# Forward pass of a graph neural network over destination-sorted edges

A Trainium2 kernel in raw Bass, and a series of changes to it. Each change is traced through the code, then its result is given.

The 206250 edges form 1612 tiles of 128, and a step table built on the chip pairs tiles with 128-node blocks in 1660 steps, run as 83 loop bodies of 20. In each of six passes Pool copies source indices into the four quarters of `IDX` and gathers node rows from a DRAM table into the ten slots of `G`. The vector engine builds a one-hot matrix in `D`, the tensor engine multiplies it with the gathered rows (in the second pass with the edge rows in `HE`) into PSUM, and the vector engine adds the sum into the step's node block. Between passes the normalisations and dense products run mostly over chunks of four blocks, shared by the scalar, tensor and vector engines. Explicit semaphores order the engines, among them `slots_free`, `staged`, `gathered` and `table_out`.

## The inputs

The reference program's inputs, by name, type and shape:

~~~text
x: float32 [6250, 128]
src: int32 [206250]
dst: int32 [206250]
edge_attr_128: float32 [206250, 128]
edge_attr_2: float32 [206250, 2]
edge_weight: float32 [206250]
L1_gnn_mW1: float32 [258, 128]
L1_gnn_mb1: float32 [128]
L1_gnn_mW2: float32 [128, 128]
L1_gnn_mb2: float32 [128]
L1_gnn_uW1: float32 [256, 128]
L1_gnn_ub1: float32 [128]
L1_gnn_uW2: float32 [128, 128]
L1_gnn_ub2: float32 [128]
L1_gnn_gamma: float32 [128]
L1_gnn_beta: float32 [128]
L2_gnn_weight: float32 [128, 128]
L2_gnn_bias: float32 [128]
L3_gnn_W1: float32 [3, 128, 128]
L3_gnn_b1: float32 [3, 128]
L3_gnn_g1: float32 [3, 128]
L3_gnn_be1: float32 [3, 128]
L3_gnn_W2: float32 [3, 128, 128]
L3_gnn_b2: float32 [3, 128]
L3_gnn_g2: float32 [3, 128]
L3_gnn_be2: float32 [3, 128]
~~~

## The kernel

This version passes the check below.

~~~python
from contextlib import ExitStack
import concourse.bass as bass
from concourse import mybir
FP32 = mybir.dt.float32
I32 = mybir.dt.int32
ALU = mybir.AluOpType
ACT = mybir.ActivationFunctionType
ENG = mybir.EngineType
NODES = 6250
EDGES = 206250
F = 128
P = 128
BLOCKS = -(-NODES // P)
LAST = NODES - (BLOCKS - 1) * P
TILES = -(-EDGES // P)
TAIL = EDGES - (TILES - 1) * P
STEPS = TILES + BLOCKS - 1
SG = -(-STEPS // P)
TROWS = SG * P
U = 20
QUARTER = U // 4
BODIES = STEPS // U
SLOTS = 10
STAGED = 1 + 4 * BODIES
EPS = 1e-5
FAR = 1 << 20
LAYERS = 3
CHUNK = 4
CHUNKS = BLOCKS // CHUNK
C1 = CHUNKS + 1
assert BODIES * U == STEPS and CHUNKS * CHUNK + 1 == BLOCKS and CHUNKS % 2 == 0 and TROWS >= TILES
def build_gnn(nc, x, src, dst, weight, attr128, attr2T, mW1, mb1, mW2, mb2, uW1, ub1, uW2, ub2, gamma, beta,
              W2g, bias2g, L3W1T, L3b1, L3g1, L3be1, L3W2T, L3b2, L3g2, L3be2, out):
    ctx = ExitStack()
    with ctx:
        def sb(name, shape, dt=FP32):
            return ctx.enter_context(nc.sbuf_tensor(name, shape, dt))
        def sem(name):
            return ctx.enter_context(nc.semaphore(name))
        src_rows = nc.dram_tensor("src_rows", (TROWS, P), I32).ap()
        dst_rows = nc.dram_tensor("dst_rows", (TROWS, P), I32).ap()
        w_rows = nc.dram_tensor("w_rows", (TROWS, P), FP32).ap()
        step_tab = nc.dram_tensor("step_tab", (2, TROWS), I32).ap()
        body_tab = nc.dram_tensor("body_tab", (2, BODIES, 32), I32).ap()
        blk_row, start_row = body_tab[0], body_tab[1]
        tables = [nc.dram_tensor(f"table{k}", (NODES, F), FP32).ap() for k in range(2)]
        X = sb("X", [P, BLOCKS, F])
        H = sb("H", [P, BLOCKS, F])
        HT = sb("HT", [P, BLOCKS * P])
        ACC = sb("ACC", [P, BLOCKS, 2 * F + 1])
        T1 = sb("T1", [P, BLOCKS, F])
        T2 = sb("T2", [P, BLOCKS * F])
        G = T2[:, 0:SLOTS * F].rearrange("p (s f) -> p s f", f=F)
        HE0 = SLOTS * F
        HE = T2[:, HE0:HE0 + SLOTS * (2 * F + 1)].rearrange("p (s f) -> p s f", f=2 * F + 1)
        D0 = HE0 + SLOTS * (2 * F + 1)
        D = T2[:, D0:D0 + 4 * P].rearrange("p (s f) -> p s f", f=P)
        DT = T2[:, D0 + 4 * P:D0 + 6 * P].rearrange("p (s f) -> p s f", f=P)
        A2 = T2[0:2, D0 + 6 * P:D0 + 6 * P + SLOTS * P].rearrange("p (s f) -> p s f", f=P)
        assert D0 + 6 * P + SLOTS * P <= BLOCKS * F
        SRC = sb("SRC", [P, TROWS + U], mybir.dt.uint16)
        REL = sb("REL", [P, TROWS])
        WT = sb("WT", [P, TROWS])
        IDX = sb("IDX", [P, 4, QUARTER], I32)
        ident = sb("ident", [P, P])
        iota = sb("iota", [P, P])
        iotai = T1[:, 1, :].bitcast(I32)
        ones = sb("ones", [P, P])
        epsc = sb("epsc", [P, 1])
        mW1s = sb("mW1s", [P, 2 * F])
        mWcs = sb("mWcs", [2, F])
        mW2s = sb("mW2s", [P, F])
        uW1s = sb("uW1s", [P, 2, F])
        uW2s = sb("uW2s", [P, F])
        Wgs = sb("Wgs", [P, F])
        lw1 = sb("lw1", [P, F])
        lw2 = sb("lw2", [P, F])
        bc = {}
        for n in ("mb1", "mb2", "ub2", "gamma", "beta", "bias2g", "g2", "be2"):
            bc[n] = sb("bc_" + n, [P, F])
        ub1c = sb("ub1c", [P, 1])
        g1c = sb("g1c", [P, 1])
        be1c = sb("be1c", [P, 1])
        b1r = sb("b1r", [1, F])
        b2r = sb("b2r", [1, F])
        thr = sb("thr", [P, BLOCKS - 1])
        thrb = sb("thrb", [P, BLOCKS - 1])
        dlasti = sb("dlasti", [P, SG], I32)
        dlast = sb("dlast", [P, SG])
        svec = sb("svec", [P, SG])
        sveci = sb("sveci", [P, SG], I32)
        bs = sb("bs", [P, SG])
        b128 = sb("b128", [P, SG])
        ts = sb("ts", [P, SG])
        es = sb("es", [P, SG])
        tsi = sb("tsi", [P, SG], I32)
        bsi = sb("bsi", [P, SG], I32)
        esi = sb("esi", [P, SG], I32)
        fill = T1[:, 0, :].bitcast(I32)
        ST = sb("ST", [P, BLOCKS, 6])
        MV = sb("MV", [P, BLOCKS, 2])
        rstd = sb("rstd", [P, BLOCKS])
        nmr = sb("nmr", [P, BLOCKS])
        rcnt = sb("rcnt", [P, BLOCKS])
        cn = sb("cn", [P, BLOCKS])
        RS = HT[:, 0:SG * P].bitcast(I32).rearrange("p (g c) -> p g c", c=P)
        RD = HT[:, SG * P:2 * SG * P].bitcast(I32).rearrange("p (g c) -> p g c", c=P)
        RW = HT[:, 2 * SG * P:3 * SG * P].rearrange("p (g c) -> p g c", c=P)
        RELF = T2[:, 0:SG * P].rearrange("p (g c) -> p g c", c=P)
        cmp = T2[:, 2 * SG * P:2 * SG * P + SG * (BLOCKS - 1)].rearrange("p (g b) -> p g b", b=BLOCKS - 1)
        SRCF = T2[:, SG * P:2 * SG * P].rearrange("p (g c) -> p g c", c=P)
        PS = [ctx.enter_context(nc.psum_tensor(f"ps{k}", [P, 512], FP32)) for k in range(8)]
        waits_passed = sem("waits_passed")
        fill_ready, consts, ident_zero = sem("fill_ready"), sem("consts"), sem("ident_zero")
        x_in, weights_in, layer_in = sem("x_in"), sem("weights_in"), sem("layer_weights_in")
        rows_in, tail_in, dlast_in = sem("edge_rows_in"), sem("tail_rows_in"), sem("dlast_in")
        cmp_ready, tau_ready, steps_ready = sem("cmp_ready"), sem("tau_ready"), sem("steps_ready")
        step_rows_out, regs_in = sem("step_rows_out"), sem("step_regs_in")
        rows_gathered, rel_ready = sem("step_rows_gathered"), sem("rel_rows_ready")
        turned, turn_copied = sem("step_rows_turned"), sem("step_table_copied")
        table_out = sem("gather_table_stored")
        staged, slots_free = sem("indices_staged"), sem("slots_free")
        onehot_ready, sum_ready, acc_ready = sem("onehot_ready"), sem("step_sum_ready"), sem("acc_initialised")
        pass_done = sem("pass_done")
        dt_ps, dt_sb, pre_ps = sem("onehotT_in_psum"), sem("onehotT_in_sbuf"), sem("edge_pre_in_psum")
        hid_ready, relu_done = sem("edge_hidden_ready"), sem("edge_relu_done")
        stats_done, aggr_done, std_ready, norm_ready = sem("stats_done"), sem("aggr_done"), sem("std_ready"), sem("norm_ready")
        h_ready, link_done, part_done = sem("h_ready"), sem("vector_link"), sem("vector_part_done")
        hT_ps, hT_sb = sem("hT_in_psum"), sem("hT_in_sbuf")
        p_ps, p_sb, q_sb = sem("pq_in_psum"), sem("p_in_sbuf"), sem("q_in_sbuf")
        s_ready, sT_ps, sT_sb = sem("mean_hidden_ready"), sem("mean_hiddenT_in_psum"), sem("mean_hiddenT_in_sbuf")
        agg_ps, agg_sb, aT_ps, aT_sb = sem("agg_in_psum"), sem("agg_in_sbuf"), sem("aggT_in_psum"), sem("aggT_in_sbuf")
        u_ps, u_sb, o_ps, o_sb = sem("updT_in_psum"), sem("updT_in_sbuf"), sem("upd_in_psum"), sem("upd_in_sbuf")
        sup_ps, sup_sb = sem("support_in_psum"), sem("support_in_sbuf")
        oT_ps, oT_sb, z_ps, z_sb = sem("outT_in_psum"), sem("outT_in_sbuf"), sem("z_in_psum"), sem("z_in_sbuf")
        zn_ready, zT_ps, zT_sb = sem("z_normed"), sem("zT_in_psum"), sem("zT_in_sbuf")
        y_ps, y_sb, yn_ready, gelu_done = sem("y_in_psum"), sem("y_in_sbuf"), sem("y_normed"), sem("layer_out_ready")
        layer_used, out_ready, out_stored = sem("layer_weights_used"), sem("out_ready"), sem("out_stored")
        gathered = [sem(f"gathered{k}") for k in range(SLOTS)]
        attr_in = [sem(f"attr_in{k}") for k in range(SLOTS)]
        copied = (hT_sb, p_sb, q_sb, sT_sb, agg_sb, aT_sb, u_sb, o_sb, sup_sb, oT_sb, z_sb, zT_sb, y_sb)
        def chunks(eng, body):
            with eng.Fori(0, CHUNKS // 2) as i:
                body(i * 2, CHUNK, 0)
                body(i * 2 + 1, CHUNK, 1)
            body(CHUNKS, 1, 0)
        def chunks_of_pe(body):
            for c in range(C1):
                body(c, CHUNK if c < CHUNKS else 1, c % 2)
        def wait_alone(eng, signal, value):
            eng.wait_ge(signal, value)
            eng.sem_inc(waits_passed, 1)
        def node_store(eng, dram, array, signal):
            eng.dma_start(dram[0:(BLOCKS - 1) * P, :].rearrange("(b p) f -> p b f", p=P),
                          array[:, 0:BLOCKS - 1, :]).then_inc(signal, 16)
            eng.dma_start(dram[(BLOCKS - 1) * P:NODES, :], array[0:LAST, BLOCKS - 1, :]).then_inc(signal, 16)
        def registers(engine, row, i, top):
            _, values = nc.values_load_multi_w_load_instructions(
                row[bass.ds(i, 1), 0:U], engines=[engine], min_val=0, max_val=top,
                skip_runtime_bounds_check_because="computed on the chip, at most the last block or tile")
            return values
        def blk(array, c, nb):
            return array[:, bass.ds(c * CHUNK, nb), :]
        def cols(array, c, nb):
            return array[:, bass.ds(c * CHUNK * P, nb * P)]
        def bank(pair, par, nb):
            return PS[pair + par][:, 0:nb * P]
        def bank3(pair, par, nb):
            return bank(pair, par, nb).rearrange("p (b f) -> p b f", f=F)
        T2n = T2[:, :].rearrange("p (b f) -> p b f", f=F)
        ONE = 2 * F
        block = ctx.enter_context(nc.Block())
        @block.sync
        def _(sp):
            sp.dma_start(X[:, 0:BLOCKS - 1, :], x[0:(BLOCKS - 1) * P, :].rearrange("(b p) f -> p b f", p=P)).then_inc(x_in, 16)
            sp.wait_ge(acc_ready, 1)
            sp.dma_start(X[0:LAST, BLOCKS - 1, :], x[(BLOCKS - 1) * P:NODES, :]).then_inc(x_in, 16)
            n0 = (TILES - 1) * P
            for rows, flat in ((src_rows, src), (dst_rows, dst), (w_rows, weight)):
                sp.dma_start(rows[0:TILES - 1, :].rearrange("t c -> (t c)").rearrange("(a b) -> a b", a=16),
                             flat[0:n0].rearrange("(a b) -> a b", a=16)).then_inc(rows_in, 16)
                sp.dma_start(rows[TILES - 1:TILES, :], flat[EDGES - P:EDGES].rearrange("(a b) -> a b", a=1)).then_inc(tail_in, 16)
            sp.wait_ge(fill_ready, 3)
            sp.dma_start(dst_rows[TILES:TROWS, :], fill[0:TROWS - TILES, :]).then_inc(rows_in, 16)
            sp.dma_start(src_rows[TILES:TROWS, :], iotai[0:TROWS - TILES, :]).then_inc(rows_in, 16)
            sp.dma_start(w_rows[TILES:TROWS, :], ones[0:TROWS - TILES, :]).then_inc(rows_in, 16)
            sp.wait_ge(tail_in, 48)
            sp.dma_start(dst_rows[TILES - 1:TILES, 0:P - TAIL], fill[0:1, 0:P - TAIL]).then_inc(rows_in, 16)
            sp.wait_ge(rows_in, 16 * 7)
            full = (TILES - 1) // P
            sp.dma_start(dlasti[:, 0:full], dst_rows[0:full * P, P - 1:P].rearrange("(g p) c -> p (g c)", p=P),
                         allow_slow_non_contiguous=True).then_inc(dlast_in, 16)
            sp.dma_start(dlasti[0:TILES - 1 - full * P, full:full + 1], dst_rows[full * P:TILES - 1, P - 1:P],
                         allow_slow_non_contiguous=True).then_inc(dlast_in, 16)
            for to, of in ((mW1s[:, 0:F], mW1[0:F, :]), (mW1s[:, F:2 * F], mW1[F:2 * F, :]), (mWcs[:, :], mW1[2 * F:2 * F + 2, :]),
                           (mW2s[:, :], mW2), (uW1s[:, 0, :], uW1[0:F, :]), (uW1s[:, 1, :], uW1[F:2 * F, :]), (uW2s[:, :], uW2),
                           (Wgs[:, :], W2g), (bc["mb1"][:, :], mb1.partition_broadcast(P)), (bc["mb2"][:, :], mb2.partition_broadcast(P)),
                           (bc["ub2"][:, :], ub2.partition_broadcast(P)), (bc["gamma"][:, :], gamma.partition_broadcast(P)),
                           (bc["beta"][:, :], beta.partition_broadcast(P)), (bc["bias2g"][:, :], bias2g.partition_broadcast(P)),
                           (ub1c[:, :], ub1.rearrange("(f a) -> f a", a=1))):
                sp.dma_start(to, of).then_inc(weights_in, 16)
            sp.wait_ge(steps_ready, 1)
            sp.dma_start(step_tab[0, :].rearrange("(g p) -> p g", p=P), bsi[:, :], allow_slow_non_contiguous=True).then_inc(step_rows_out, 16)
            sp.dma_start(step_tab[1, :].rearrange("(g p) -> p g", p=P), esi[:, :], allow_slow_non_contiguous=True).then_inc(step_rows_out, 16)
            sp.wait_ge(step_rows_out, 32)
            for k in range(2):
                sp.dma_start(body_tab[k, :, 0:U], step_tab[k, 0:STEPS].rearrange("(i u) -> i u", u=U)).then_inc(regs_in, 16)
            sp.wait_ge(h_ready, C1)
            node_store(sp, tables[0], H, table_out)
            sp.wait_ge(p_sb, C1 + 1)
            node_store(sp, tables[1], T2n, table_out)
            sp.wait_ge(regs_in, 32)
            sp.wait_ge(acc_ready, 2)
            with sp.Fori(0, BODIES) as i:
                first = registers(ENG.SP, start_row, i, EDGES - P)
                for u in range(U):
                    k = u % SLOTS
                    sp.wait_ge(slots_free, i * U + (STEPS + u + 1))
                    sp.dma_start(HE[:, k, F:2 * F], attr128[bass.ds(first[u], P), :]).then_inc(attr_in[k], 16)
                    sp.dma_start(A2[:, k, :], attr2T[:, bass.ds(first[u], P)]).then_inc(attr_in[k], 16)
            sp.wait_ge(sup_sb, C1 + 1)
            node_store(sp, tables[0], T1, table_out)
            with sp.Fori(0, LAYERS) as l:
                wait_alone(sp, layer_used, l)
                wait_alone(sp, gelu_done, l * C1)
                for to, of in ((lw1[:, :], L3W1T[bass.ds(l * F, F), :]), (lw2[:, :], L3W2T[bass.ds(l * F, F), :]),
                               (b1r[:, :], L3b1[bass.ds(l, 1), :]), (b2r[:, :], L3b2[bass.ds(l, 1), :]),
                               (bc["g2"][:, :], L3g2[bass.ds(l, 1), :].broadcast_to([P, F])),
                               (bc["be2"][:, :], L3be2[bass.ds(l, 1), :].broadcast_to([P, F])),
                               (g1c[:, :], L3g1[bass.ds(l * F, F), :]), (be1c[:, :], L3be1[bass.ds(l * F, F), :])):
                    sp.dma_start(to, of).then_inc(layer_in, 16)
                sp.wait_ge(h_ready, 4 * C1)
                node_store(sp, tables[1], H, table_out)
            sp.wait_ge(out_ready, 1)
            node_store(sp, out, X, out_stored)
            sp.wait_ge(out_stored, 32)
        @block.gpsimd
        def _(pool):
            pool.memset(fill[:, :], FAR).then_inc(fill_ready, 1)
            pool.iota(iotai[:, :], pattern=[[1, P]], base=0, channel_multiplier=0).then_inc(fill_ready, 1)
            pool.memset(ones[:, :], 1.0).then_inc(fill_ready, 1)
            pool.iota(sveci[:, :], pattern=[[P, SG]], base=0, channel_multiplier=1).then_inc(consts, 1)
            pool.memset(ident[:, :], 0.0).then_inc(ident_zero, 1)
            pool.wait_ge(ident_zero, 1)
            pool.affine_select(out=ident[:, :], in_=ident[:, :], compare_op=ALU.not_equal, fill=1.0, base=0,
                               pattern=[[-1, P]], channel_multiplier=1).then_inc(consts, 1)
            pool.memset(epsc[:, :], EPS).then_inc(consts, 1)
            pool.memset(SRC[:, TROWS:TROWS + U], 0).then_inc(consts, 1)
            pool.wait_ge(rows_in, 16 * 7)
            pool.wait_ge(steps_ready, 1)
            for g in range(SG):
                for rows, to in ((src_rows, RS), (dst_rows, RD), (w_rows, RW)):
                    pool.indirect_dma_start(to[:, g, :], None, rows, bass.IndirectOffsetOnAxis(ap=tsi[:, g:g + 1], axis=0)
                                            ).then_inc(rows_gathered, 16)
            pool.sem_inc(slots_free, SLOTS)
            pool.wait_ge(turn_copied, 3 * SG)
            def stage(col, q, n):
                pool.tensor_copy(IDX[:, q, :], SRC[:, bass.ds(col, QUARTER)]).then_inc(staged, 1)
            def gathers(table, stored, at):
                wait_alone(pool, table_out, stored)
                stage(0, 0, 0)
                with pool.Fori(0, BODIES) as i:
                    for q in range(4):
                        stage(i * U + (q + 1) * QUARTER, (q + 1) % 4, 0)
                        pool.wait_ge(staged, at * STAGED + (i * 4 + q + 1))
                        for u in range(q * QUARTER, (q + 1) * QUARTER):
                            wait_alone(pool, slots_free, at * STEPS + (i * U + u + 1))
                            pool.indirect_dma_start(G[:, u % SLOTS, :], None, table,
                                                    bass.IndirectOffsetOnAxis(ap=IDX[:, q, u % QUARTER:u % QUARTER + 1], axis=0)
                                                    ).then_inc(gathered[u % SLOTS], 16)
                wait_alone(pool, staged, (at + 1) * STAGED)
            gathers(tables[0], 32, 0)
            gathers(tables[1], 64, 1)
            gathers(tables[0], 96, 2)
            with pool.Fori(0, LAYERS) as l:
                gathers(tables[1], l * 32 + 128, l + 3)
        @block.scalar
        def _(act):
            for s in copied:
                if s not in (q_sb, agg_sb, o_sb, sup_sb):
                    act.sem_inc(s, 1)
            def stds(n):
                act.wait_ge(aggr_done, n * 6)
                act.activation(rstd[:, :], MV[:, :, 1], ACT.Sqrt, bias=epsc[:, 0:1]).then_inc(std_ready, 1)
            def relu_norm(n):
                act.wait_ge(norm_ready, n)
                def body(c, nb, par):
                    for j in range(nb):
                        b = c * CHUNK + j
                        last = act.activation(H[:, b, :], X[:, b, :], ACT.Relu, bias=nmr[:, bass.ds(b, 1)], scale=rstd[:, bass.ds(b, 1)])
                    last.then_inc(h_ready, 1)
                chunks(act, body)
            def copy_out(ready, done, to, pair, func=ACT.Copy, base=0, as_blocks=False, **kw):
                def body(c, nb, par):
                    act.wait_ge(ready, base + c + 1)
                    if as_blocks:
                        act.activation(blk(to, c, nb), bank3(pair, par, nb), func, **kw).then_inc(done, 1)
                    else:
                        act.activation(cols(to, c, nb), bank(pair, par, nb), func, **kw).then_inc(done, 1)
                chunks(act, body)
            act.wait_ge(consts, 4)
            stds(1)
            relu_norm(1)
            for k in range(3 * SG):
                act.wait_ge(turned, k + 1)
                act.activation((SRC, REL, WT)[k % 3][:, k // 3 * P:(k // 3 + 1) * P], PS[k % 4][:, 0:P], ACT.Copy).then_inc(turn_copied, 1)
            stds(2)
            relu_norm(2)
            copy_out(hT_ps, hT_sb, HT, 0)
            copy_out(p_ps, p_sb, T2n, 2, as_blocks=True)
            act.wait_ge(table_out, 64)
            with act.Fori(0, BODIES) as i:
                for u in range(U + 1):
                    if u < U:
                        act.wait_ge(dt_ps, i * U + u + 1)
                        act.activation(DT[:, u % 2, :], PS[u % 2][:, 0:P], ACT.Copy).then_inc(dt_sb, 1)
                    if u >= 1:
                        act.wait_ge(hid_ready, i * U + u)
                        act.activation(HE[:, (u - 1) % SLOTS, 0:F], HE[:, (u - 1) % SLOTS, 0:F], ACT.Relu).then_inc(relu_done, 1)
            copy_out(sT_ps, sT_sb, T2, 0)
            copy_out(aT_ps, aT_sb, T2, 4)
            copy_out(u_ps, u_sb, T2, 6, func=ACT.Relu, bias=ub1c[:, 0:1])
            stds(3)
            stds(4)
            relu_norm(4)
            copy_out(hT_ps, hT_sb, HT, 0, base=C1)
            stds(5)
            relu_norm(5)
            with act.Fori(0, LAYERS) as l:
                copy_out(oT_ps, oT_sb, HT, 0, base=l * C1)
                copy_out(z_ps, z_sb, T1, 2, base=l * C1, as_blocks=True)
                stds(l * 2 + 6)
                act.wait_ge(layer_in, l * 128 + 128)
                copy_out(zT_ps, zT_sb, HT, 4, func=ACT.Gelu, base=l * C1, bias=be1c[:, 0:1], scale=g1c[:, 0:1])
                copy_out(y_ps, y_sb, T1, 6, base=l * C1, as_blocks=True)
                stds(l * 2 + 7)
                def layer_out(c, nb, par):
                    act.wait_ge(yn_ready, l * C1 + c + 1)
                    act.activation(blk(H, c, nb), blk(T1, c, nb), ACT.Gelu).then_inc(gelu_done, 1)
                chunks(act, layer_out)
        @block.tensor
        def _(pe):
            pe.wait_ge(consts, 4)
            pe.wait_ge(fill_ready, 3)
            for g in range(SG):
                pe.wait_ge(cmp_ready, g + 1)
                mm = pe.matmul(PS[7][:, 0:BLOCKS - 1], ones[:, :], cmp[:, g, :], start=(g == 0), stop=(g == SG - 1))
            mm.then_inc(tau_ready, 1)
            for k in range(3 * SG):
                pe.wait_ge(rel_ready, k // 3 * 2 + min(k % 3 + 1, 2))
                if k >= 4:
                    pe.wait_ge(turn_copied, k - 3)
                pe.transpose(PS[k % 4][:, 0:P], (SRCF, RELF, RW)[k % 3][:, k // 3, :], ident[:, :]).then_inc(turned, 1)
            def step_sums(at):
                with pe.Fori(0, BODIES) as i:
                    for u in range(U):
                        pe.wait_ge(gathered[u % SLOTS], (at * BODIES + i) * 32 + 16 * (u // SLOTS + 1))
                        pe.wait_ge(onehot_ready, at * STEPS + (i * U + u + 1))
                        pe.matmul(PS[4 + u % 4][:, 0:F], D[:, u % 4, :], G[:, u % SLOTS, :], start=True, stop=True).then_inc(sum_ready, 1)
            def turn(ready, offset, ps, sb_, array, pair, base=0):
                def body(c, nb, par):
                    pe.wait_ge(ready, c + offset)
                    pe.wait_ge(sb_, base + c)
                    for j in range(nb):
                        mm = pe.transpose(PS[pair + par][:, j * P:(j + 1) * P], array[:, c * CHUNK + j, :], ident[:, :])
                    mm.then_inc(ps, 1)
                chunks_of_pe(body)
            def times(ready, offset, ps, sb_, arrayT, weights, pair, base=0, bias=None):
                def body(c, nb, par):
                    pe.wait_ge(ready, c + offset)
                    pe.wait_ge(sb_, base + c)
                    for j in range(nb):
                        to = PS[pair + par][:, j * P:(j + 1) * P]
                        if bias is not None:
                            pe.matmul(to, ones[0:1, :], bias, start=True, stop=False)
                        mm = pe.matmul(to, arrayT[:, bass.ds((c * CHUNK + j) * P, P)], weights, start=bias is None, stop=True)
                    mm.then_inc(ps, 1)
                chunks_of_pe(body)
            pe.wait_ge(weights_in, 16 * 15)
            step_sums(0)
            turn(h_ready, C1 + 1, hT_ps, hT_sb, H, 0)
            def pq(c, nb, par):
                pe.wait_ge(hT_sb, c + 2)
                pe.wait_ge(p_sb, c)
                pe.wait_ge(q_sb, c)
                for j in range(nb):
                    lhs = HT[:, bass.ds((c * CHUNK + j) * P, P)]
                    pe.matmul(PS[2 + par][:, j * P:(j + 1) * P], lhs, mW1s[:, 0:F], start=True, stop=True)
                    mm = pe.matmul(PS[4 + par][:, j * P:(j + 1) * P], lhs, mW1s[:, F:2 * F], start=True, stop=True)
                mm.then_inc(p_ps, 1)
            chunks_of_pe(pq)
            pe.wait_ge(regs_in, 32)
            pe.wait_ge(q_sb, C1 + 1)
            with pe.Fori(0, BODIES) as i:
                b = registers(ENG.PE, blk_row, i, BLOCKS - 1)
                for u in range(U + 2):
                    if u < U:
                        pe.wait_ge(onehot_ready, i * U + (STEPS + u + 1))
                        pe.transpose(PS[u % 2][:, 0:P], D[:, u % 4, :], ident[:, :]).then_inc(dt_ps, 1)
                    if 1 <= u <= U:
                        v, k = u - 1, (u - 1) % SLOTS
                        pe.wait_ge(dt_sb, i * U + u)
                        pe.wait_ge(attr_in[k], i * 64 + 32 * (v // SLOTS + 1))
                        pe.matmul(PS[2 + v % 2][:, 0:F], DT[:, v % 2, :], T1[:, b[v], :], start=True, stop=False)
                        pe.matmul(PS[2 + v % 2][:, 0:F], A2[:, k, :], mWcs[:, :], start=False, stop=True).then_inc(pre_ps, 1)
                    if u >= 2:
                        v, k = u - 2, (u - 2) % SLOTS
                        pe.wait_ge(relu_done, i * U + u - 1)
                        pe.matmul(PS[4 + v % 4][:, 0:2 * F + 1], D[:, v % 4, :], HE[:, k, :], start=True, stop=True).then_inc(sum_ready, 1)
            turn(s_ready, 1, sT_ps, sT_sb, ACC[:, :, 0:F], 0)
            times(sT_sb, 2, agg_ps, agg_sb, T2, mW2s[:, :], 2)
            turn(agg_sb, 2, aT_ps, aT_sb, ACC[:, :, 0:F], 4)
            def update(c, nb, par):
                pe.wait_ge(aT_sb, c + 2)
                pe.wait_ge(u_sb, c)
                pe.matmul(bank(6, par, nb), uW1s[:, 0, :], cols(HT, c, nb), start=True, stop=False)
                pe.matmul(bank(6, par, nb), uW1s[:, 1, :], cols(T2, c, nb), start=False, stop=True).then_inc(u_ps, 1)
            chunks_of_pe(update)
            times(u_sb, 2, o_ps, o_sb, T2, uW2s[:, :], 0)
            turn(h_ready, 2 * C1 + 1, hT_ps, hT_sb, H, 0, base=C1)
            times(hT_sb, C1 + 2, sup_ps, sup_sb, HT, Wgs[:, :], 2)
            step_sums(2)
            with pe.Fori(0, LAYERS) as l:
                step_sums(l + 3)
                pe.wait_ge(layer_in, l * 128 + 128)
                turn(pass_done, l * C1 + 1, oT_ps, oT_sb, T1, 0, base=l * C1)
                times(oT_sb, l * C1 + 2, z_ps, z_sb, HT, lw1[:, :], 2, base=l * C1, bias=b1r[:, :])
                turn(zn_ready, l * C1 + 1, zT_ps, zT_sb, T1, 4, base=l * C1)
                times(zT_sb, l * C1 + 2, y_ps, y_sb, HT, lw2[:, :], 6, base=l * C1, bias=b2r[:, :])
        @block.vector
        def _(dve):
            links = [0]
            def link(ins):
                ins.then_inc(link_done, 1)
                links[0] += 1
                dve.wait_ge(link_done, links[0])
            for s in (q_sb, agg_sb, o_sb, sup_sb):
                dve.sem_inc(s, 1)
            def per_block(body):
                with dve.Fori(0, BLOCKS // 7) as i:
                    for j in range(7):
                        body(i * 7 + j)
            def statistics(array, n, wait=None):
                if wait is None:
                    per_block(lambda b: dve.bn_stats(ST[:, b, :], array[:, b, :]).then_inc(stats_done, 1))
                wait_alone(dve, stats_done, n * BLOCKS)
                steps = (lambda: dve.tensor_tensor(MV[:, :, 0], ST[:, :, 1], ST[:, :, 4], ALU.add),
                         lambda: dve.tensor_tensor(MV[:, :, 1], ST[:, :, 1], ST[:, :, 4], ALU.subtract),
                         lambda: dve.tensor_tensor(ST[:, :, 2], ST[:, :, 2], ST[:, :, 5], ALU.add),
                         lambda: dve.scalar_tensor_tensor(MV[:, :, 1], MV[:, :, 1], 0.25, MV[:, :, 1], ALU.mult, ALU.mult),
                         lambda: dve.tensor_scalar(MV[:, :, 0], MV[:, :, 0], 0.5, None, ALU.mult),
                         lambda: dve.scalar_tensor_tensor(MV[:, :, 1], ST[:, :, 2], 1.0 / F, MV[:, :, 1], ALU.mult, ALU.add))
                for k, step in enumerate(steps):
                    step().then_inc(aggr_done, 1)
                    dve.wait_ge(aggr_done, (n - 1) * len(steps) + (k + 1))
            def rstds(n):
                dve.wait_ge(std_ready, n)
                dve.reciprocal(rstd[:, :], rstd[:, :]).then_inc(part_done, 1)
                dve.wait_ge(part_done, n)
                dve.scalar_tensor_tensor(nmr[:, :], MV[:, :, 0], -1.0, rstd[:, :], ALU.mult, ALU.mult).then_inc(norm_ready, 1)
            link(dve.memset(X[:, BLOCKS - 1, :], 0.0))
            dve.sem_inc(acc_ready, 1)
            dve.wait_ge(consts, 4)
            link(dve.tensor_copy(iota[:, :], iotai[:, :]))
            link(dve.tensor_copy(svec[:, :], sveci[:, :]))
            link(dve.memset(dlast[:, :], float(FAR)))
            link(dve.tensor_scalar(thrb[:, :], iota[:, 0:BLOCKS - 1], 1.0, float(P), ALU.add, ALU.mult))
            dve.wait_ge(dlast_in, 32)
            full = (TILES - 1) // P
            dve.tensor_copy(dlast[:, 0:full], dlasti[:, 0:full])
            link(dve.tensor_copy(dlast[0:TILES - 1 - full * P, full:full + 1], dlasti[0:TILES - 1 - full * P, full:full + 1]))
            for g in range(SG):
                dve.tensor_scalar(cmp[:, g, :], thrb[:, :], dlast[:, g:g + 1], None, ALU.is_gt).then_inc(cmp_ready, 1)
            dve.wait_ge(tau_ready, 1)
            link(dve.scalar_tensor_tensor(thr[:, :], iota[:, 0:BLOCKS - 1], 1.0, PS[7][:, 0:BLOCKS - 1], ALU.add, ALU.add))
            for g in range(SG):
                last = dve.tensor_scalar(cmp[:, g, :], thr[:, :], svec[:, g:g + 1], None, ALU.is_le, ALU.add, accum_out=bs[:, g:g + 1])
            link(last)
            link(dve.tensor_tensor(ts[:, :], svec[:, :], bs[:, :], ALU.subtract))
            dve.tensor_scalar(es[:, :], ts[:, :], float(P), float(EDGES - P), ALU.mult, ALU.min)
            dve.tensor_scalar(b128[:, :], bs[:, :], float(P), None, ALU.mult)
            dve.tensor_copy(tsi[:, :], ts[:, :])
            link(dve.tensor_copy(bsi[:, :], bs[:, :]))
            dve.tensor_copy(esi[:, :], es[:, :]).then_inc(steps_ready, 1)
            dve.wait_ge(x_in, 32)
            statistics(X, 1)
            rstds(1)
            dve.wait_ge(rows_gathered, 16 * 3 * SG)
            for g in range(SG):
                dve.tensor_copy(SRCF[:, g, :], RS[:, g, :]).then_inc(rel_ready, 1)
                dve.tensor_scalar(RELF[:, g, :], RD[:, g, :], b128[:, g:g + 1], None, ALU.subtract).then_inc(rel_ready, 1)
            dve.wait_ge(turn_copied, 3 * SG)
            dve.wait_ge(regs_in, 32)
            def onehot(i, u, weighted):
                col = bass.ds(i * U + u, 1)
                return dve.tensor_scalar(D[:, u % 4, :], iota[:, :], REL[:, col], WT[:, col] if weighted else None,
                                         ALU.is_equal, ALU.mult if weighted else ALU.bypass).then_inc(onehot_ready, 1)
            def accumulate(i, u, at, to, width):
                dve.wait_ge(sum_ready, at * STEPS + (i * U + u + 1))
                dve.wait_ge(slots_free, at * STEPS + (i * U + u + SLOTS))
                dve.tensor_tensor(to, to, PS[4 + u % 4][:, 0:width], ALU.add).then_inc(slots_free, 1)
            def pass_sums(at, array, weighted):
                with dve.Fori(0, BODIES) as i:
                    b = registers(ENG.DVE, blk_row, i, BLOCKS - 1)
                    for u in range(U + 2):
                        if u < U:
                            onehot(i, u, weighted)
                        if u >= 2:
                            accumulate(i, u - 2, at, array[:, b[u - 2], :], F)
                wait_alone(dve, slots_free, (at + 1) * STEPS + SLOTS)
            dve.wait_ge(h_ready, C1)
            pass_sums(0, X, True)
            statistics(X, 2)
            rstds(2)
            def q_out(c, nb, par):
                dve.wait_ge(p_ps, c + 1)
                for j in range(nb):
                    last = dve.tensor_tensor(T1[:, c * CHUNK + j, :], PS[4 + par][:, j * P:(j + 1) * P], bc["mb1"][:, :], ALU.add)
                last.then_inc(q_sb, 1)
            chunks(dve, q_out)
            dve.wait_ge(table_out, 64)
            dve.memset(HE[:, :, ONE:ONE + 1], 1.0)
            link(dve.memset(ACC[:, :, :], 0.0))
            dve.sem_inc(acc_ready, 1)
            with dve.Fori(0, BODIES) as i:
                b = registers(ENG.DVE, blk_row, i, BLOCKS - 1)
                for u in range(U + 2):
                    if u < U:
                        onehot(i, u, False)
                    if 1 <= u <= U:
                        v, k = u - 1, (u - 1) % SLOTS
                        dve.wait_ge(pre_ps, i * U + u)
                        dve.wait_ge(gathered[k], i * 32 + 16 * (v // SLOTS + 1) + BODIES * 32)
                        dve.tensor_tensor(HE[:, k, 0:F], PS[2 + v % 2][:, 0:F], G[:, k, :], ALU.add).then_inc(hid_ready, 1)
                    if u >= 2:
                        accumulate(i, u - 2, 1, ACC[:, b[u - 2], :], 2 * F + 1)
            dve.wait_ge(slots_free, 2 * STEPS + SLOTS)
            link(dve.tensor_scalar(rcnt[:, :], ACC[:, :, ONE], 1.0, None, ALU.max))
            link(dve.reciprocal(rcnt[:, :], rcnt[:, :]))
            link(dve.tensor_tensor(cn[:, :], ACC[:, :, ONE], rcnt[:, :], ALU.mult))
            def mean_hidden(c, nb, par):
                for j in range(nb):
                    b = c * CHUNK + j
                    last = dve.tensor_scalar(ACC[:, b, 0:F], ACC[:, b, 0:F], rcnt[:, bass.ds(b, 1)], None, ALU.mult)
                last.then_inc(s_ready, 1)
            chunks(dve, mean_hidden)
            def agg_out(c, nb, par):
                dve.wait_ge(agg_ps, c + 1)
                for j in range(nb):
                    b = c * CHUNK + j
                    last = dve.scalar_tensor_tensor(ACC[:, b, 0:F], bc["mb2"][:, :], cn[:, bass.ds(b, 1)], PS[2 + par][:, j * P:(j + 1) * P], ALU.mult, ALU.add)
                last.then_inc(agg_sb, 1)
            chunks(dve, agg_out)
            wide = lambda n, nb: bc[n][:, :].rearrange("p (a f) -> p a f", a=1).broadcast_to([P, nb, F])
            def residual(c, nb, par):
                dve.tensor_tensor(blk(H, c, nb), blk(H, c, nb), wide("ub2", nb), ALU.add).then_inc(s_ready, 1)
            chunks(dve, residual)
            dve.wait_ge(s_ready, 2 * C1)
            def upd_out(c, nb, par):
                dve.wait_ge(o_ps, c + 1)
                dve.tensor_tensor(blk(T1, c, nb), bank3(0, par, nb), blk(H, c, nb), ALU.add).then_inc(o_sb, 1)
            chunks(dve, upd_out)
            dve.wait_ge(o_sb, C1 + 1)
            statistics(T1, 3)
            rstds(3)
            def normed(n, to, signal, base):
                wait_alone(dve, norm_ready, n)
                def body(c, nb, par):
                    for j in range(nb):
                        b = c * CHUNK + j
                        last = dve.tensor_scalar(to[:, b, :], to[:, b, :], MV[:, b, 0:1], rstd[:, bass.ds(b, 1)], ALU.subtract, ALU.mult)
                    last.then_inc(signal, 1)
                chunks(dve, body)
            def times_plus(array, scale, shift, plus, signal_a, a0, signal_b):
                def one(c, nb, par):
                    dve.tensor_tensor(blk(array, c, nb), blk(array, c, nb), wide(scale, nb), ALU.mult).then_inc(signal_a, 1)
                def two(c, nb, par):
                    dve.wait_ge(signal_a, a0 + c + 1)
                    dve.tensor_tensor(blk(array, c, nb), blk(array, c, nb), wide(shift, nb) if plus is None else blk(plus, c, nb),
                                      ALU.add).then_inc(signal_b, 1)
                chunks(dve, one)
                chunks(dve, two)
            normed(3, T1, s_ready, 0)
            dve.wait_ge(s_ready, 3 * C1)
            times_plus(T1, "gamma", "beta", None, s_ready, 3 * C1, o_sb)
            def add_to_x(c, nb, par):
                dve.wait_ge(o_sb, c + C1 + 2)
                dve.tensor_tensor(blk(X, c, nb), blk(X, c, nb), blk(T1, c, nb), ALU.add).then_inc(s_ready, 1)
            chunks(dve, add_to_x)
            dve.wait_ge(s_ready, 5 * C1)
            statistics(X, 4)
            rstds(4)
            def support_out(c, nb, par):
                dve.wait_ge(sup_ps, c + 1)
                dve.tensor_copy(blk(T1, c, nb), bank3(2, par, nb)).then_inc(sup_sb, 1)
            chunks(dve, support_out)
            def bias_init(c, nb, par):
                dve.tensor_copy(blk(H, c, nb), wide("bias2g", nb)).then_inc(s_ready, 1)
            dve.wait_ge(hT_sb, 2 * C1 + 1)
            chunks(dve, bias_init)
            dve.wait_ge(s_ready, 6 * C1)
            pass_sums(2, H, True)
            def relu_to_x(c, nb, par):
                dve.scalar_tensor_tensor(blk(X, c, nb), blk(H, c, nb), 0.0, blk(X, c, nb), ALU.max, ALU.add).then_inc(s_ready, 1)
            chunks(dve, relu_to_x)
            dve.wait_ge(s_ready, 7 * C1)
            statistics(X, 5)
            rstds(5)
            dve.wait_ge(h_ready, 4 * C1)
            with dve.Fori(0, LAYERS) as l:
                wait_alone(dve, gelu_done, l * C1)
                def out_init(c, nb, par):
                    dve.tensor_tensor(blk(T1, c, nb), blk(H, c, nb), ACC[:, bass.ds(c * CHUNK, nb), F:2 * F], ALU.add).then_inc(agg_sb, 1)
                chunks(dve, out_init)
                wait_alone(dve, agg_sb, (l + 2) * C1 + 1)
                pass_sums(l + 3, T1, False)
                dve.sem_inc(pass_done, C1)
                wait_alone(dve, z_sb, (l + 1) * C1 + 1)
                statistics(T1, l * 2 + 6)
                rstds(l * 2 + 6)
                normed(l * 2 + 6, T1, zn_ready, 0)
                wait_alone(dve, y_sb, (l + 1) * C1 + 1)
                statistics(T1, l * 2 + 7)
                rstds(l * 2 + 7)
                dve.wait_ge(layer_in, l * 128 + 128)
                wait_alone(dve, table_out, l * 32 + 128)
                def shifted_h(c, nb, par):
                    dve.tensor_tensor(blk(H, c, nb), blk(H, c, nb), wide("be2", nb), ALU.add).then_inc(q_sb, 1)
                chunks(dve, shifted_h)
                normed(l * 2 + 7, T1, q_sb, 0)
                wait_alone(dve, q_sb, (l * 3 + 3) * C1 + 1)
                times_plus(T1, "g2", None, H, q_sb, (l * 3 + 3) * C1 + 1, yn_ready)
                dve.sem_inc(layer_used, 1)
            dve.wait_ge(gelu_done, LAYERS * C1)
            def final(c, nb, par):
                dve.tensor_tensor(blk(X, c, nb), blk(X, c, nb), blk(H, c, nb), ALU.add).then_inc(s_ready, 1)
            chunks(dve, final)
            dve.wait_ge(s_ready, 8 * C1)
            dve.sem_inc(out_ready, 1)
_INS = ["x", "src", "dst", "edge_weight", "edge_attr_128", "edge_attr_2", "L1_gnn_mW1", "L1_gnn_mb1", "L1_gnn_mW2", "L1_gnn_mb2",
        "L1_gnn_uW1", "L1_gnn_ub1", "L1_gnn_uW2", "L1_gnn_ub2", "L1_gnn_gamma", "L1_gnn_beta", "L2_gnn_weight", "L2_gnn_bias",
        "L3_gnn_W1", "L3_gnn_b1", "L3_gnn_g1", "L3_gnn_be1", "L3_gnn_W2", "L3_gnn_b2", "L3_gnn_g2", "L3_gnn_be2"]
def kernel(**inputs):
    import numpy as np
    import concourse.bacc as bacc
    from concourse.bass_utils import run_bass_kernel_spmd
    nc = bacc.Bacc("TRN2", target_bir_lowering=False, num_devices=1)
    layout = {"edge_attr_2": lambda a: a.T,
              "L3_gnn_W1": lambda a: a.transpose(0, 2, 1).reshape(LAYERS * F, F),
              "L3_gnn_W2": lambda a: a.transpose(0, 2, 1).reshape(LAYERS * F, F),
              "L3_gnn_g1": lambda a: a.reshape(LAYERS * F, 1),
              "L3_gnn_be1": lambda a: a.reshape(LAYERS * F, 1)}
    arrays, args = {}, []
    for name in _INS:
        a = np.asarray(inputs[name])
        a = np.ascontiguousarray(layout[name](a) if name in layout else a)
        arrays[f"in_{name}"] = a
        args.append(nc.dram_tensor(f"in_{name}", a.shape, mybir.dt.from_np(a.dtype), kind="ExternalInput").ap())
    out = nc.dram_tensor("out", (NODES, F), FP32, kind="ExternalOutput").ap()
    build_gnn(nc, *args, out)
    r = run_bass_kernel_spmd(nc, [arrays], core_ids=[0])
    return r.results[0]["out"]
~~~

## The check

Each version is built for the chip and then run in the instruction-level simulator with its race detector on. The run must end, and the outputs must be finite and agree with the reference within bounds. A version can fail by a data race (a PSUM bank conflict among them), a semaphore race, a deadlock, NaN or inf, wrong values, a read of memory that it has not written, or a refusal by the build. The simulator fills memory that was never written with NaN and refuses most reads of bytes that still belong to an earlier tile.

## Change 1, to the kernel above

~~~diff
--- before.py
+++ after.py
@@ -148,8 +148,8 @@
             for c in range(C1):
                 body(c, CHUNK if c < CHUNKS else 1, c % 2)
         def wait_alone(eng, signal, value):
+            eng.wait_ge(consts, 1)
             eng.wait_ge(signal, value)
-            eng.sem_inc(waits_passed, 1)
         def node_store(eng, dram, array, signal):
             eng.dma_start(dram[0:(BLOCKS - 1) * P, :].rearrange("(b p) f -> p b f", p=P),
                           array[:, 0:BLOCKS - 1, :]).then_inc(signal, 16)
~~~

The change makes `wait_alone` wait for `consts` to reach 1 before it waits on `signal`, and drops the increment of `waits_passed` that followed. Two things are to be checked: whether `consts` reaches 1 without depending on any engine held in `wait_alone`, and whether the wait on `signal` still holds back the instruction that follows each call, with no `sem_inc` behind it.

Pool raises `consts` four times near the head of its queue: with the iota into `sveci`, with `affine_select`, and with the memsets of `epsc` and of `SRC[:, TROWS:TROWS + U]`. The one wait among them, `pool.wait_ge(ident_zero, 1)`, is met by Pool's own memset of `ident`. Pool's first `wait_alone` stands in `gathers`, behind all four. Apart from its creation, every line that names `consts` is an increment or a `wait_ge`, so once raised it stays up. It reaches 1 without any engine held in `wait_alone` having to move.

The helper now ends with `eng.wait_ge(signal, value)`, and the instruction after each call stands directly behind it in the same engine's stream. Thresholds are unchanged, such as `at * STEPS + (i * U + u + 1)` before a gather. The Trainium skill, in "DMA: Bandwidth & Descriptors", places a DMA's semaphore wait on the issuing sequencer before dispatch, so the gather is held too. `waits_passed` occurs in two lines, its creation and the dropped increment. The same semaphores and counts therefore guard every call.

Verdict: it passes the check.

Result: the version passed the check.

## Change 2, to the kernel above

~~~diff
--- before.py
+++ after.py
@@ -43,7 +43,7 @@
         step_tab = nc.dram_tensor("step_tab", (2, TROWS), I32).ap()
         body_tab = nc.dram_tensor("body_tab", (2, BODIES, 32), I32).ap()
         blk_row, start_row = body_tab[0], body_tab[1]
-        tables = [nc.dram_tensor(f"table{k}", (NODES, F), FP32).ap() for k in range(2)]
+        tables = [nc.dram_tensor(f"table{k}", (BLOCKS * P, F), FP32).ap() for k in range(2)]
         X = sb("X", [P, BLOCKS, F])
         H = sb("H", [P, BLOCKS, F])
         HT = sb("HT", [P, BLOCKS * P])
~~~

The change declares the two DRAM buffers in `tables` with `BLOCKS * P` rows instead of `NODES`. Two things are to be checked: whether every index that `gathers` takes from `SRC` through `IDX` names a row that `node_store` has written, and whether the slices in `node_store` still match in shape and address the same node rows of each table.

`SRC` is filled from `SRCF`, a copy of `RS`, which holds rows of `src_rows` picked by `tsi`. Steps run from 0 to 1663 and `tsi` is the step less its block number, so every row it picks lies in 0 to 1663. Rows 0 to 1611 come from `src` and hold node numbers 0 to 6249; rows 1612 to 1663 come from `iotai` and hold 0 to 127. The last staging copy also reads column 1664, which Pool's memset set to 0. `node_store` writes table rows 0 to 6143 and 6144 to 6249, so each index names a stored row, and the 22 added rows lie above the largest index.

The first slice, `dram[0:(BLOCKS - 1) * P, :]`, has 48 × 128 = 6144 rows for `array[:, 0:BLOCKS - 1, :]`. The second still ends at `NODES` and has 106 rows for `array[0:LAST, BLOCKS - 1, :]`. A row is still `F` = 128 floats, so node n begins at float 128n for both the store and the gather. Shapes and addresses match.

Verdict: it passes the check.

Result: the version passed the check.

## Change 3, on top of change 2

~~~diff
--- before.py
+++ after.py
@@ -268,7 +268,6 @@
                             pool.indirect_dma_start(G[:, u % SLOTS, :], None, table,
                                                     bass.IndirectOffsetOnAxis(ap=IDX[:, q, u % QUARTER:u % QUARTER + 1], axis=0)
                                                     ).then_inc(gathered[u % SLOTS], 16)
-                wait_alone(pool, staged, (at + 1) * STAGED)
             gathers(tables[0], 32, 0)
             gathers(tables[1], 64, 1)
             gathers(tables[0], 96, 2)
~~~

The change removes the wait on `staged` for `(at + 1) * STAGED` that closed each call of `gathers`. Two things are to be checked: whether the last write of `IDX[:, 0, :]` in one pass is ordered before `stage(0, 0, 0)` of the next pass writes it again, and whether each later wait on `staged` still proves that the `IDX` quarter it guards is complete.

A pass issues 333 copies into `IDX`: `stage(0, 0, 0)` and four in each of 83 bodies. At i = 82, q = 3 the 333rd writes `IDX[:, 0, :]`, since `(q + 1) % 4` is 0. The wait behind it, `at * STAGED + (i * 4 + q + 1)`, asks for 332 in the first pass. The second pass then waits for `table_out` at 64, raised by the sync engine's stores, and issues `stage(0, 0, 0)` into the same quarter. The Trainium skill's "GPSIMD Engine Reference" says a completion holds back only what waits on its semaphore. No wait between the two copies counts copy 333, so the two writes are unordered.

With m = i * 4 + q, copy m + 1 of a pass fills quarter m % 4. Each Q7 core takes instructions in turn, so copies complete in issue order, and waiting for m + 1 above `at * STAGED` still proves that quarter.

The same core serves the same partitions in both copies, so the hazard between different cores that the page describes does not arise here. The detector requires a wait, and the second write of `IDX` is a data race.

Verdict: it fails with a data race.

Result: the version failed with a data race.

~~~text
RaceCondition: Single-core race (core 0)
WRITE(IDX) without proper synchronization with prior op WRITE(IDX) which is Pool instruction #2040, but this WRITE is only synchronized with Pool instructions through #2034.
Prior Instruction I-693 :  PL TensorCopy out=[dt.int32@IDX_set:[[20, 128], [1, 5]]] in=[dt.uint16@SRC_set:R[Pool_tmp_698][[1684, 128], [1, 5]]]  update:S[indices_staged]++1
Current Instruction I-740 :  PL TensorCopy out=[dt.int32@IDX_set:[[20, 128], [1, 5]]] in=[dt.uint16@SRC_set:[[1684, 128], [1, 5]]]  update:S[indices_staged]++1
~~~

## Change 4, to the kernel above

~~~diff
--- before.py
+++ after.py
@@ -173,7 +173,6 @@
         @block.sync
         def _(sp):
             sp.dma_start(X[:, 0:BLOCKS - 1, :], x[0:(BLOCKS - 1) * P, :].rearrange("(b p) f -> p b f", p=P)).then_inc(x_in, 16)
-            sp.wait_ge(acc_ready, 1)
             sp.dma_start(X[0:LAST, BLOCKS - 1, :], x[(BLOCKS - 1) * P:NODES, :]).then_inc(x_in, 16)
             n0 = (TILES - 1) * P
             for rows, flat in ((src_rows, src), (dst_rows, dst), (w_rows, weight)):
@@ -268,7 +267,6 @@
                             pool.indirect_dma_start(G[:, u % SLOTS, :], None, table,
                                                     bass.IndirectOffsetOnAxis(ap=IDX[:, q, u % QUARTER:u % QUARTER + 1], axis=0)
                                                     ).then_inc(gathered[u % SLOTS], 16)
-                wait_alone(pool, staged, (at + 1) * STAGED)
             gathers(tables[0], 32, 0)
             gathers(tables[1], 64, 1)
             gathers(tables[0], 96, 2)
~~~

The change removes the sync engine's wait on `acc_ready` before the load of the last block of `X`, and the wait on `staged` that ended `gathers`. Two things are to be checked: whether the vector memset of `X[:, BLOCKS - 1, :]` is ordered before that load, and whether successive passes' writes of `IDX[:, 0, :]` are ordered.

After four `sem_inc` the vector engine runs `link(dve.memset(X[:, BLOCKS - 1, :], 0.0))`, which writes all 128 partitions of block 48, and raises `acc_ready` once that memset has completed. The sync engine's second load writes `X[0:LAST, BLOCKS - 1, :]`, partitions 0 to 105 of the same block. With the wait gone, both loads head the sync queue with no wait before them. The Trainium skill, in "Trainium Architecture — The Big Picture", has engines run in parallel and meet only through semaphores. `dve.wait_ge(x_in, 32)` stands behind the memset and orders only what follows it. The memset can land after the load and leave zeros in 106 node rows: a data race on `X`.

In `gathers` the 333rd copy of a pass writes `IDX[:, 0, :]`, while the last wait on `staged` asks for 332. The next pass's `stage(0, 0, 0)` writes that quarter again, so this pair is unordered too. It comes second: it lies behind the first pass's 1660 gathers, which wait for a table made from the loaded `X`.

Verdict: it fails with a data race.

Result: the version failed with a data race.

~~~text
RaceCondition: Single-core race (core 0)
WRITE(X) without proper synchronization with prior op WRITE(X) which is DVE instruction #1, but this WRITE is only synchronized with DVE instructions through #0. The current op is SDMA packets on HWDGE queue of SP (qSPDynamicHW) engines 0,1 (#1 on engine 0).
Prior Instruction I-4780 : DVE Memset out=[dt.float32@X_set+6144:[[6272, 128], [1, 128]]] mode=Const constant=0  update:S[vector_link]++1
Current Instruction I-53 :  SP DMACopy out=[dt.float32@X_set+6144:[[6272, 106], [1, 128]]] in=[dt.float32@in_x_set+786432:[[128, 106], [1, 128]]] queue=qSPDynamicHW mode=Copy oob_is_err=True cce_op=AluOpType.bypass single_packet=False ant_dge_precooked=True  update:S[x_in]+=16
~~~

## Change 5, on top of change 2

~~~diff
--- before.py
+++ after.py
@@ -110,7 +110,6 @@
         cmp = T2[:, 2 * SG * P:2 * SG * P + SG * (BLOCKS - 1)].rearrange("p (g b) -> p g b", b=BLOCKS - 1)
         SRCF = T2[:, SG * P:2 * SG * P].rearrange("p (g c) -> p g c", c=P)
         PS = [ctx.enter_context(nc.psum_tensor(f"ps{k}", [P, 512], FP32)) for k in range(8)]
-        waits_passed = sem("waits_passed")
         fill_ready, consts, ident_zero = sem("fill_ready"), sem("consts"), sem("ident_zero")
         x_in, weights_in, layer_in = sem("x_in"), sem("weights_in"), sem("layer_weights_in")
         rows_in, tail_in, dlast_in = sem("edge_rows_in"), sem("tail_rows_in"), sem("dlast_in")
@@ -148,8 +147,8 @@
             for c in range(C1):
                 body(c, CHUNK if c < CHUNKS else 1, c % 2)
         def wait_alone(eng, signal, value):
+            eng.wait_ge(consts, 1)
             eng.wait_ge(signal, value)
-            eng.sem_inc(waits_passed, 1)
         def node_store(eng, dram, array, signal):
             eng.dma_start(dram[0:(BLOCKS - 1) * P, :].rearrange("(b p) f -> p b f", p=P),
                           array[:, 0:BLOCKS - 1, :]).then_inc(signal, 16)
@@ -173,7 +172,6 @@
         @block.sync
         def _(sp):
             sp.dma_start(X[:, 0:BLOCKS - 1, :], x[0:(BLOCKS - 1) * P, :].rearrange("(b p) f -> p b f", p=P)).then_inc(x_in, 16)
-            sp.wait_ge(acc_ready, 1)
             sp.dma_start(X[0:LAST, BLOCKS - 1, :], x[(BLOCKS - 1) * P:NODES, :]).then_inc(x_in, 16)
             n0 = (TILES - 1) * P
             for rows, flat in ((src_rows, src), (dst_rows, dst), (w_rows, weight)):
~~~

The change deletes `waits_passed`, makes `wait_alone` wait on `consts` before `signal` with no increment after, and removes the sync engine's first wait on `acc_ready`. Two things are to be checked: whether each wait on `signal` in `wait_alone` still holds back what follows it, and whether the memset of `X[:, BLOCKS - 1, :]` is ordered before the load into `X[0:LAST, BLOCKS - 1, :]`.

`waits_passed` stands in two lines of the version it starts from, its creation and the increment in `wait_alone`, and both go together. `consts` is raised by Pool's iota into `sveci` and by three further Pool instructions, all ahead of Pool's first `wait_alone`, so the added wait is met. `eng.wait_ge(signal, value)` keeps its threshold, and the engine's next instruction stands behind it. Each call still holds back what follows.

Block 48 of `X` has two early writers. The vector engine's first memset, `dve.memset(X[:, BLOCKS - 1, :], 0.0)`, covers 128 partitions; the sync engine's load of `x[(BLOCKS - 1) * P:NODES, :]` covers partitions 0 to 105. `dve.sem_inc(acc_ready, 1)` follows the completed memset, but the sync engine now issues its load without asking for it. Its remaining wait, `sp.wait_ge(acc_ready, 2)`, comes far behind the load. `dve.wait_ge(x_in, 32)` orders the load before the statistics, not the memset before the load.

Either write can land last. A late memset would zero 106 loaded node rows, so this is a data race on `X`.

Verdict: it fails with a data race.

Result: the version failed with a data race.

~~~text
RaceCondition: Single-core race (core 0)
WRITE(X) without proper synchronization with prior op WRITE(X) which is DVE instruction #1, but this WRITE is only synchronized with DVE instructions through #0. The current op is SDMA packets on HWDGE queue of SP (qSPDynamicHW) engines 0,1 (#1 on engine 0).
Prior Instruction I-4792 : DVE Memset out=[dt.float32@X_set+6144:[[6272, 128], [1, 128]]] mode=Const constant=0  update:S[vector_link]++1
Current Instruction I-53 :  SP DMACopy out=[dt.float32@X_set+6144:[[6272, 106], [1, 128]]] in=[dt.float32@in_x_set+786432:[[128, 106], [1, 128]]] queue=qSPDynamicHW mode=Copy oob_is_err=True cce_op=AluOpType.bypass single_packet=False ant_dge_precooked=True  update:S[x_in]+=16
~~~
